# A change to a kernel

A Trainium2 kernel in raw Bass. Each change is traced through the code before it is run; then its result is given, and at the end why.

## The inputs

The reference program's inputs, by name, type and shape:

~~~text
L0_attn_a_x: float32 [2, 2048, 256]
L0_attn_a_Wq: float32 [256, 1024]
L0_attn_a_Wk: float32 [256, 1024]
L0_attn_a_Wv: float32 [256, 1024]
L0_attn_a_Wo: float32 [1024, 256]
L0_attn_a_bo: float32 [256]
L0_attn_b_W_q: float32 [256, 256]
L0_attn_b_W_k: float32 [256, 256]
L0_attn_b_W_v: float32 [256, 256]
L0_attn_b_W_o: float32 [256, 256]
L0_attn_b_log_c: float32 []
L0_attn_b_beta: float32 []
L0_attn_b_attention_bias: float32 []
L0_ffn_W_lin: float32 [256, 256]
L0_ffn_b_lin: float32 [256]
L0_ffn_gate_w: float32 [8, 256]
L0_ffn_left: float32 [8, 256, 4]
L0_ffn_right: float32 [8, 4, 256]
~~~

## The kernel

This version passes the check below. Parts that the changes do not touch are left out, as marked.

~~~python
from contextlib import ExitStack
import concourse.bass as bass
from concourse import mybir
F32 = mybir.dt.float32
F32R = mybir.dt.float32r
BF16 = mybir.dt.bfloat16
U32 = mybir.dt.uint32
ALU = mybir.AluOpType
ACT = mybir.ActivationFunctionType
AX = mybir.AxisListType
P = 128
BATCH, SEQ, D = 2, 2048, 256
TB = SEQ // P
NT = BATCH * TB
KC = D // P
LN_EPS = 1e-5
BANK = 512
class Env:
    pass
def make_env(nc, ctx):
    e = Env()
    e.ctx = ctx
    e.X = ctx.enter_context(nc.sbuf_tensor("X", [P, NT, D], F32))
# ... lines 24 to 30 left out
def stage_load(nc, env, x):
    with ExitStack() as ctx:
# ... lines 33 to 37 left out
        def _(sp):
            for q in range(4):
                sl = slice(q * NT // 4, (q + 1) * NT // 4)
                sp.dma_start(env.X[:, sl, :], xv[:, sl, :]).then_inc(x_loaded, 16)
            sp.wait_ge(x_loaded, 64)
# ... lines 43 to 52 left out
def stage_ln_stats(nc, env, name):
    with ExitStack() as ctx:
# ... lines 55 to 57 left out
        step = env.ctx.enter_context(nc.semaphore(f"{name}_step"))
        var_done = env.ctx.enter_context(nc.semaphore(f"{name}_var_done"))
        std_done = env.ctx.enter_context(nc.semaphore(f"{name}_std_done"))
        block = ctx.enter_context(nc.Block())
        @block.vector
        def _(dve):
            with dve.Fori(0, NT) as t:
                nc.vector.bn_stats(stats[:, bass.ds(t, 1), :].rearrange("p a s -> p (a s)"),
                                   env.X[:, bass.ds(t, 1), :].rearrange("p a d -> p (a d)")).then_inc(stats_done, 1)
            dve.wait_ge(stats_done, NT)
            m0, v0, m1, v1 = (stats[:, :, i] for i in (1, 2, 4, 5))
            nc.vector.tensor_tensor(tmp[:, 0, :], m0, m1, ALU.add).then_inc(step, 1)
            nc.vector.tensor_tensor(tmp[:, 1, :], m0, m1, ALU.subtract).then_inc(step, 1)
            nc.vector.tensor_tensor(tmp[:, 2, :], v0, v1, ALU.add).then_inc(step, 1)
            dve.wait_ge(step, 3)
            nc.vector.tensor_scalar(env.mean[:, :], tmp[:, 0, :], 0.5, None, ALU.mult).then_inc(step, 1)
            nc.vector.tensor_tensor(tmp[:, 3, :], tmp[:, 1, :], tmp[:, 1, :], ALU.mult).then_inc(step, 1)
            dve.wait_ge(step, 5)
            nc.vector.tensor_scalar(tmp[:, 3, :], tmp[:, 3, :], D / 4.0, None, ALU.mult).then_inc(step, 1)
            dve.wait_ge(step, 6)
            nc.vector.tensor_tensor(tmp[:, 0, :], tmp[:, 2, :], tmp[:, 3, :], ALU.add).then_inc(var_done, 1)
            dve.wait_ge(std_done, 1)
            nc.vector.reciprocal(env.rstd[:, :], tmp[:, 1, :]).then_inc(step, 1)
            dve.wait_ge(step, 7)
        @block.scalar
        def _(act):
            act.wait_ge(var_done, 1)
            nc.scalar.activation(tmp[:, 1, :], tmp[:, 0, :], ACT.Sqrt, bias=env.ln_eps[:, 0:1],
                                 scale=1.0 / D).then_inc(std_done, 1)
E, R = 8, 4
NB_OUT = D + E + E * R
def stage_ffn(nc, env, name, w_cat, right_aug, out=None):
    RA = E * R + 1
    with ExitStack() as ctx:
        def sb(n, shape, dt=F32):
            return ctx.enter_context(nc.sbuf_tensor(f"{name}_{n}", shape, dt))
        def sem(n):
            return env.ctx.enter_context(nc.semaphore(f"{name}_{n}"))
# ... lines 96 to 99 left out
        xnT = sb("xnT", [P, 2, D])
# ... lines 101 to 115 left out
        passed = sem("passed")
        block = ctx.enter_context(nc.Block())
        def ps_xT(j):
            return env.psum[:, j * BANK:j * BANK + D]
        def ps_joint(j, a, b):
            return env.psum[:, (2 + j) * BANK + a:(2 + j) * BANK + b]
        def ps_tlT(j):
            return env.psum[0:RA, (4 + j) * BANK:(4 + j) * BANK + P]
        def tile_of_X(t):
            return env.X[:, bass.ds(t, 1), :].rearrange("p a d -> p (a d)")
        @block.sync
        def _(sp):
            sp.dma_start(wc[:, :, :], w_cat.rearrange("(c p) n -> p c n", p=P)).then_inc(w_loaded, 16)
            sp.dma_start(ra[:, :], right_aug).then_inc(w_loaded, 16)
            if out is not None:
                ov = out.rearrange("(t p) d -> p t d", p=P)
                for q in range(8):
                    n = NT // 8
                    sp.wait_ge(x_added, (q + 1) * n)
                    sp.dma_start(ov[:, q * n:(q + 1) * n, :], env.X[:, q * n:(q + 1) * n, :]).then_inc(stored, 16)
                sp.wait_ge(stored, 16 * 8)
# ... lines 137 to 143 left out
        def _(dve):
            n_chain = [0]
            def link(ins, per_iter, i, k):
                ins.then_inc(chain, 1)
                dve.wait_ge(chain, i * per_iter + k)
                dve.sem_inc(passed, 1)
            def normalize(t, j, first=False):
                if not first:
# ... lines 152 to 157 left out
            def route(t, j):
                dve.wait_ge(joint_done, t + 1)
                nc.vector.reduce_max(nmax[:, j:j + 1], ps_joint(j, D, D + E), AX.X, negate=True).then_inc(max_done, 1)
# ... lines 161 to 171 left out
                nc.vector.tensor_tensor(tl[:, j, 0:E * R].rearrange("p (e r) -> p e r", r=R),
                                        ps_joint(j, D + E, NB_OUT).rearrange("p (e r) -> p e r", r=R),
                                        wgt[:, j, 2, :].unsqueeze(2).to_broadcast([P, E, R]),
                                        ALU.mult).then_inc(tl_done, 1)
            def add(t, j):
                dve.wait_ge(lora_done, t + 1)
                nc.vector.tensor_tensor(tile_of_X(t), ps_joint(j, 0, D), tile_of_X(t), ALU.add).then_inc(x_added, 1)
            for j in range(2):
                nc.vector.tensor_scalar(xn[:, j, :], env.X[:, j, :], env.mean[:, j:j + 1], env.rstd[:, j:j + 1],
                                        ALU.subtract, ALU.mult).then_inc(xn_done, 1)
            with dve.Fori(0, NT // 2 - 1) as pair:
# ... lines 183 to 188 left out
            for j in range(2):
                route(NT - 2 + j, j)
            for j in range(2):
                dve.wait_ge(lora_done, NT - 1 + j)
                nc.vector.tensor_tensor(env.X[:, NT - 2 + j, :], ps_joint(j, 0, D), env.X[:, NT - 2 + j, :],
                                        ALU.add).then_inc(x_added, 1)
            dve.wait_ge(x_added, NT)
        @block.scalar
        def _(act):
# ... lines 198 to 200 left out
            def exps(t, j):
                act.wait_ge(max_done, t + 1)
                nc.scalar.activation(prob[:, j, :], ps_joint(j, D, D + E), ACT.Exp, bias=nmax[:, j:j + 1],
# ... lines 204 to 207 left out
            nc.scalar.preload_act_table_set("exp_and_others")
            with act.Fori(0, NT // 2) as pair:
# ... lines 210 to 217 left out
        def _(pe):
# ... lines 219 to 232 left out
            def lora(t, j):
                pe.wait_ge(tl_done, t + 1)
                pe.sem_inc(passed, 1)
                nc.tensor.transpose(ps_tlT(j), tl[:, j, :], env.ident[:, :]).then_inc(tlT_done, 1)
                pe.wait_ge(tlT_copied, t + 1)
                nc.tensor.matmul(ps_joint(j, 0, D), tlT[:, j, :], ra[:, :], start=False, stop=True,
# ... lines 239 to 245 left out
            with pe.Fori(1, NT // 2) as pair:
# ... lines 247 to 256 left out
NIB = SEQ // IB
SCALE = DH ** -0.5
NEG = -1e30
def stage_attn_a(nc, env, wqk, wv, wo, bo, slopes):
    UNITS = 2 * TB
    chunks, evacs = [], []
    for u in range(UNITS):
        n = (u // 2 + 1) * P
        chunks.append([(a, min(a + 2 * BANK, n)) for a in range(0, n, 2 * BANK)])
# ... lines 266 to 274 left out
    def count(flags, upto):
        return sum(flags[:upto])
    n_dve = count(on_dve, NEV)
# ... lines 278 to 281 left out
    with ExitStack() as ctx:
        def sb(n, shape, dt=F32):
            return ctx.enter_context(nc.sbuf_tensor(f"a_{n}", shape, dt))
        def sem(n):
            return env.ctx.enter_context(nc.semaphore(f"a_{n}"))
        xn = sb("xn", [P, 4, D])
        xnT = sb("xnT", [P, KC, SEQ])
        wqk_sb = sb("wqk", [P, 2, 2, KC, 2, DH])
        wv_sb = sb("wv", [P, KC, 2 * DH])
        wo_sb = sb("wo", [P, D])
        bo_sb = sb("bo", [P, D])
        slope_sb = sb("slope", [P, HA])
        iota_j = sb("iota_j", [P, SEQ])
        bias = sb("bias", [P, 2, SEQ])
        mask = sb("mask", [P, P], BF16)
        q_st = sb("q_st", [P, 2, SEQ], F32R)
        k_hi = sb("k_hi", [P, 2, SEQ], F32R)
        k_lo = sb("k_lo", [P, 2, SEQ], F32R)
        v_sb = sb("v", [P, TB, 2 * DH])
        srow = sb("srow", [P, ROWS, SEQ])
# ... lines 302 to 314 left out
        scores_done, max_done, nmax_done = sem("scores_done"), sem("max_done"), sem("nmax_done")
        exp_done, zinv_done, zrep_done = sem("exp_done"), sem("zinv_done"), sem("zrep_done")
        probT_done, act_evac, dve_evac = sem("probT_done"), sem("act_evac"), sem("dve_evac")
        zT_done, zT_copied, av_done, oT_done = sem("zT_done"), sem("zT_copied"), sem("av_done"), sem("oT_done")
        op_done, x_added = sem("op_done"), sem("x_added")
        passed = sem("passed")
        block = ctx.enter_context(nc.Block())
        def bank(i, a=0, b=BANK):
            return env.psum[:, i * BANK + a:i * BANK + b]
        def ps_scores(c, width):
            return env.psum[:, (c % 2) * 2 * BANK:(c % 2) * 2 * BANK + width]
        def evacuate(eng, copy, u, g, dve_side):
            h, it = u % 2, u // 2
            il = it % 2
            for i, (a, z) in enumerate(evacs[u]):
# ... lines 330 to 332 left out
                eng.wait_ge(probT_done, g * NEV + e + 1)
                if it % 2 == 0 and i == 0 or (it % 2 == 0 and count(on_dve, e) == count(on_dve, evac0[u]) and dve_side):
                    if it >= 2:
                        eng.wait_ge(av_done, g * NIB + it // 2)
                    else:
                        eng.wait_ge(av_done, g * NIB)
# ... lines 339 to 341 left out
        def _(sp):
            sp.dma_start(bo_sb[:, :], bo.to_broadcast([P, D])).then_inc(consts, 16)
            sp.dma_start(slope_sb[:, :], slopes.to_broadcast([P, HA])).then_inc(consts, 16)
            with sp.Fori(0, BATCH) as b:
                with sp.Fori(0, PAIRS) as hp:
                    g = b * PAIRS + hp
                    sp.wait_ge(proj_done, g * NPROJ)
                    for h in range(2):
                        for c in range(2):
                            sp.dma_start(wqk_sb[:, h, :, :, c, :],
                                         wqk[bass.ds(hp * 2 + h, 1)].rearrange("a p t c d -> p (a t) c d")
                                         ).then_inc(w_loaded, 16)
                    sp.dma_start(wv_sb[:, :, :], wv[bass.ds(hp, 1)].rearrange("a p c d -> p (a c) d")).then_inc(w_loaded, 16)
                    sp.wait_ge(op_done, g * NIB)
                    sp.dma_start(wo_sb[:, :], wo[bass.ds(hp, 1)].rearrange("a p d -> p (a d)")).then_inc(wo_loaded, 16)
        @block.gpsimd
        def _(pool):
            pool.iota(iota_j[:, :], pattern=[[1, SEQ]], base=0, channel_multiplier=0,
# ... lines 360 to 365 left out
        def _(dve):
            dve.wait_ge(consts, 32)
            dve.wait_ge(iota_done, 1)
            with dve.Fori(0, BATCH) as b:
                with dve.Fori(0, TB // 4) as quad:
                    for j in range(4):
                        t = b * TB + quad * 4 + j
                        dve.wait_ge(xT_done, (b * TB + quad * 4) * 1)
                        xt = env.X[:, bass.ds(t, 1), :].rearrange("p a d -> p (a d)")
                        nc.vector.tensor_scalar(xn[:, j, :], xt, env.mean[:, bass.ds(t, 1)],
                                                env.rstd[:, bass.ds(t, 1)], ALU.subtract, ALU.mult).then_inc(xn_done, 1)
                    for j in range(4):
                        t = b * TB + quad * 4 + j
                        xt = env.X[:, bass.ds(t, 1), :].rearrange("p a d -> p (a d)")
                        dve.wait_ge(xn_done, t + 1)
                        nc.vector.tensor_tensor(xt, xt, bo_sb[:, :], ALU.add).then_inc(x_added, 1)
                with dve.Fori(0, PAIRS) as hp:
                    g = b * PAIRS + hp
                    added = b * TB + TB + g * NIB
                    for h in range(2):
                        dve.wait_ge(max_done, g * NCH)
                        nc.vector.tensor_scalar(bias[:, h, :], iota_j[:, :], slope_sb[:, bass.ds(hp * 2 + h, 1)],
                                                -1.0 / SCALE, ALU.mult, ALU.mult).then_inc(bias_done, 1)
                    for v in range(NQK):
                        blk, h, t = v // 4, v // 2 % 2, v % 2
                        cols = slice(blk * BANK, (blk + 1) * BANK)
# ... lines 392 to 400 left out
                    for s in range(STEPS):
                        u = s
                        if u < UNITS:
# ... lines 404 to 408 left out
                            for i, (a, z) in enumerate(chunks[u]):
                                dve.wait_ge(scores_done, g * NCH + chunk0[u] + i + 1)
                                dve.sem_inc(passed, 1)
                                nc.vector.tensor_tensor_reduce(
                                    out=srow[:, row, a:z], in0=ps_scores(chunk0[u] + i, z - a), in1=bias[:, h, a:z],
                                    scale=1.0, scalar=-3e38, op0=ALU.add, op1=ALU.max,
# ... lines 415 to 432 left out
                        for ib in range(NIB):
                            if av_step[ib] + 1 == s:
                                dve.wait_ge(av_done, g * NIB + ib + 1)
# ... lines 436 to 442 left out
                            if op_step[ib] + 1 == s:
                                dve.wait_ge(op_done, g * NIB + ib + 1)
                                dve.wait_ge(x_added, added + ib)
                                xt = env.X[:, bass.ds(b * TB + 2 * ib, 2), :].rearrange("p a d -> p (a d)")
# ... lines 447 to 451 left out
        def _(act):
            nc.scalar.preload_act_table_set("exp_and_others")
            with act.Fori(0, BATCH) as b:
                with act.Fori(0, TB // 4) as quad:
                    for c in range(KC):
                        k = (b * (TB // 4) + quad) * KC + c
                        act.wait_ge(xT_done, (b * TB + quad * 4 + 4))
                        nc.scalar.activation(xnT[:, c, bass.ds(quad * BANK, BANK)], bank(4 + c), ACT.Copy
                                             ).then_inc(xT_copied, 1)
                with act.Fori(0, PAIRS) as hp:
                    g = b * PAIRS + hp
                    act.wait_ge(av_done, g * NIB)
# ... lines 464 to 467 left out
                    act.wait_ge(scores_done, g * NCH)
                    for v in range(NQK):
                        blk, h, t = v // 4, v // 2 % 2, v % 2
                        cols = slice(blk * BANK, (blk + 1) * BANK)
# ... lines 472 to 474 left out
                    for s in range(STEPS):
                        if 0 <= s - 1 < UNITS:
# ... lines 477 to 479 left out
                            nc.scalar.activation(srow[:, u % ROWS, 0:n], srow[:, u % ROWS, 0:n], ACT.Exp,
                                                 bias=nmax[:, u:u + 1], scale=SCALE,
                                                 accum_out=zsum[:, u:u + 1]).then_inc(exp_done, 1)
                        for ib in range(NIB):
                            if av_step[ib] == s:
                                act.wait_ge(av_done, g * NIB + ib + 1)
                                act.wait_ge(oT_done, g * NIB + ib)
                                nc.scalar.activation(zT[:, :], bank(6 + ib % 2, IB, BANK), ACT.Copy).then_inc(zT_copied, 1)
# ... lines 488 to 490 left out
        def _(pe):
            pe.wait_ge(mask_done, 2)
            with pe.Fori(0, BATCH) as b:
                with pe.Fori(0, TB // 4) as quad:
# ... lines 495 to 502 left out
                pe.sem_inc(passed, 1)
                with pe.Fori(0, PAIRS) as hp:
# ... lines 505 to 514 left out
                    for v in range(NQK):
# ... lines 516 to 520 left out
                        for c in range(KC):
                            last = nc.tensor.matmul(bank((NV + v) % 4),
                                                    wqk_sb[:, h, t, c, :, :].rearrange("p a d -> p (a d)"),
                                                    xnT[:, c, blk * BANK:(blk + 1) * BANK],
# ... lines 525 to 527 left out
                    def scores(u):
                        it, h = u // 2, u % 2
                        rows = slice(it * P, (it + 1) * P)
                        for i, (a, z) in enumerate(chunks[u]):
# ... lines 532 to 534 left out
                            for s0 in range(a, z, BANK):
                                s1 = min(s0 + BANK, z)
                                o = ps_scores(c, 2 * BANK)[:, s0 - a:s1 - a]
# ... lines 538 to 544 left out
                            last.then_inc(scores_done, 1)
                    def transposes(u):
                        pe.wait_ge(exp_done, g * UNITS + u + 1)
                        for i, (a, z) in enumerate(evacs[u]):
                            e = evac0[u] + i
                            p = e - 2
                            if p >= 0:
                                if on_dve[p]:
                                    pe.wait_ge(dve_evac, g * n_dve + count(on_dve, p + 1))
                                else:
                                    pe.wait_ge(act_evac, g * n_act + p + 1 - count(on_dve, p + 1))
# ... lines 556 to 562 left out
                    def product_with_v(ib):
# ... lines 564 to 574 left out
                        pe.wait_ge(dve_evac, g * n_dve + count(on_dve, e))
                        pe.wait_ge(act_evac, g * n_act + e - count(on_dve, e))
# ... lines 577 to 582 left out
                        last.then_inc(av_done, 1)
# ... lines 584 to 602 left out
HB, DB = 16, 16
GUARD = 1e-5
FLOOR = 1e-12
AUG = DB + 2
SPLITS = 7
Q_PARTS, K_PARTS = "hmlhmhl", "hmlmhlh"
KST = SPLITS * AUG
# ... lines 610 to 628 stand in the diff
        w_in = y_ring[:, 3, 0:KC * 3 * D].rearrange("p (c n) -> p c n", c=KC)
        sq = a_ring[:, 0, 0:2 * 3 * D].rearrange("p (j n) -> p j n", j=2)
        osq = y_ring[:, 0:2, :].rearrange("p a n -> p (a n)")
        oT = y_ring[:, 2, 0:2 * D].rearrange("p (j n) -> p j n", j=2)
        wo_sb = y_ring[:, 3, 0:KC * D].rearrange("p (c n) -> p c n", c=KC)
        ra_rep = sb("ra_rep", [P, 2, SEQ])
        qT = sb("qT", [KST, 2, SEQ], BF16)
        kT = sb("kT", [KST, 2, SEQ], BF16)
        v_aug = sb("v_aug", [P, 2, TB, 32])
# ... lines 638 to 640 left out
        arr = sb("arr", [P, 4, TB * HB])
        o_sb = sb("o_sb", [P, BANK])
        zinv = sb("zinv", [P, TB])
        sc = sb("sc", [P, 24])
        NS_Q, E_K, EN_K, CAP_K = range(4)
        tmp = a_ring[:, 0, :].rearrange("p (i n) -> p i n", n=TB * HB)
        nsq = a_ring[:, 1, 0:3 * TB * HB].rearrange("p (i n) -> p i n", n=TB * HB)
        ons = a_ring[:, 2, 0:3 * TB * HB].rearrange("p (i n) -> p i n", n=TB * HB)
        raT = a_ring[:, 3, 0:2 * P].rearrange("p (c k) -> p c k", c=2)
# ... lines 650 to 656 stand in the diff
        block = ctx.enter_context(nc.Block())
        def bank(i, a=0, b=BANK):
            return env.psum[:, i * BANK + a:i * BANK + b]
        def half_ps(j):
            return env.psum[:, j * 2 * BANK:(j + 1) * 2 * BANK]
        (LOGC, BETA, C, SC, NEG_S, SHIFT, XMAX, ONE, MINUS1, C2, NEG_C) = range(11)
        def col(i, n=1):
# ... lines 664 to 679 stand in the diff
                sp.wait_ge(S["ra_stored"], (b + 1) * 16)
                def load_ra(h, j):
                    g = b * HB + h
                    if not (isinstance(h, int) and h < 2):
                        sp.wait_ge(S["scores_read"], (g - 1) * 2 * NCHK)
                    else:
                        sp.wait_ge(S["scores_read"], b * HB * 2 * NCHK)
                    src = ra_scratch[bass.ds(b, 1)].rearrange("a (t h) k -> (a h) t k", h=HB)[bass.ds(h, 1)]
                    sp.dma_start(ra_rep[:, j, :].rearrange("p (t k) -> p t k", k=P), src.to_broadcast([P, TB, P])
                                 ).then_inc(S[f"ra_loaded{j}"], 16)
                load_ra(0, 0)
                load_ra(1, 1)
                with sp.Fori(0, HB // 2 - 1) as i:
                    load_ra(i * 2 + 2, 0)
# ... lines 694 to 699 stand in the diff
            nc.gpsimd.memset(v_aug[:, :, :, :], 0.0).then_inc(S["zeroed"], 1)
# ... lines 701 to 713 stand in the diff
                def of(i):
                    return arr[:, i, :].rearrange("p (t h) -> p t h", h=HB)[:, :, bass.ds(h, 1)]
                def toks(i):
# ... lines 717 to 726 stand in the diff
                step(nc.gpsimd.memset(aug[:, 0, :, DB + 1:AUG], 1.0))
                step(nc.gpsimd.tensor_copy(aug[:, 1, :, 0:DB], toks(1)))
                step(nc.gpsimd.tensor_copy(aug[:, 1, :, DB:DB + 1], of(E_K)))
                step(nc.gpsimd.tensor_copy(aug[:, 1, :, DB + 1:AUG], of(EN_K)))
                sync()
                pool.wait_ge(S["grpT_done"], g * 4)
                pool.sem_inc(S["passed"], 1)
                a2 = aug[:, :, :, :].rearrange("p a t d -> p (a t) d")
                s2 = stack[:, :, :, :, :].rearrange("p a t s d -> p (a t) s d")
                for i in range(3):
                    step(nc.gpsimd.tensor_copy(s2[:, :, i, :], a2))
                    sync()
                    if i < 2:
                        step(nc.gpsimd.tensor_tensor(a2, a2, s2[:, :, i, :], ALU.subtract))
                        sync()
                for i, order in enumerate((Q_PARTS, K_PARTS)):
                    for n_s in range(3, SPLITS):
                        step(nc.gpsimd.tensor_copy(stack[:, i, :, n_s, :], stack[:, i, :, "hml".index(order[n_s]), :]))
# ... lines 745 to 758 stand in the diff
            def link(ins):
                n_chain[0] += 1
                ins.then_inc(S["chain"], 1)
                dve.wait_ge(S["chain"], n_chain[0])
            T = 11
            dve.sem_inc(S["sum_done"], A_RING)
            dve.wait_ge(S["scal_loaded"], 16)
            link(nc.vector.memset(col(ONE), 1.0))
            link(nc.vector.memset(col(MINUS1), -1.0))
# ... lines 768 to 787 left out
            link(nc.vector.tensor_scalar(col(NEG_S), col(T + 3), -1.0, None, ALU.mult))
            link(nc.vector.tensor_scalar(col(SHIFT), col(T + 3), MAX_DIST / 2, None, ALU.mult))
# ... lines 790 to 803 left out
            def t3(x):
                return x.rearrange("p t (h d) -> p t h d", d=DB)
            with dve.Fori(0, BATCH) as b:
                base[0], base[1] = b * FACTORS + n0, 0
                dve.wait_ge(S["x_added"], b * TB)
                for t in range(TB):
                    if t >= 4:
                        dve.wait_ge(S["xT_done"], b * TB + t - 3)
                    nc.vector.tensor_scalar(xn[:, t % 4, :], env.X[:, bass.ds(b * TB + t, 1), :].rearrange("p a d -> p (a d)"),
                                            env.mean[:, bass.ds(b * TB + t, 1)], env.rstd[:, bass.ds(b * TB + t, 1)],
                                            ALU.subtract, ALU.mult).then_inc(S["xn_done"], 1)
                nh = nsq.rearrange("p a (t h) -> p a t h", h=HB)
                for t in range(TB):
                    dve.wait_ge(S["sq_done"], b * TB + t + 1)
                    nc.vector.reduce_sum(nh[:, :, t, :], sq[:, t % 2, :].rearrange("p (a h d) -> p a h d", a=3, d=DB),
                                         AX.X).then_inc(S["nsq_done"], 1)
# ... lines 820 to 840 left out
                for i, f in enumerate((3, 4, 2)):
                    dst = tok[:, i, :, :].rearrange("p t n -> p (t n)").rearrange("p (n d) -> p n d", d=DB)
                    chained(nc.vector.tensor_tensor(dst, dst, tmp[:, f, :].unsqueeze(2).to_broadcast([P, TB * HB, DB]),
                                                    ALU.mult))
                dve.sem_inc(S["factors_done"], 1)
                def root_sum(g, k):
# ... lines 847 to 853 stand in the diff
                    dve.wait_ge(S["sum_done"], g * NCHK + k + 1)
                    for s in range(2):
                        dve.wait_ge(S["scores_done"], g * 2 * NCHK + 2 * k + s + 1)
                        nc.vector.scalar_tensor_tensor(out=a[:, s * HALF:(s + 1) * HALF],
                                                       in0=ra_rep[:, j, s * HALF:(s + 1) * HALF], scalar=cap[:, j, k:k + 1],
                                                       in1=half_ps(s), op0=ALU.min, op1=ALU.mult).then_inc(S["scores_read"], 1)
                def clamp(g, k):
                    a = a_ring[:, slot(A_RING, k), :]
                    dve.wait_ge(S["scores_read"], g * 2 * NCHK + 2 * k + 2)
                    nc.vector.tensor_scalar(a, a, 1.0, 1.0 + GUARD, ALU.add, ALU.max).then_inc(S["a_ready"], 1)
# ... lines 864 to 867 left out
                def out_copy(g):
                    dve.wait_ge(S["av_done"], av((g + 1) * NCHK))
                    dve.wait_ge(S["oT_done"], g)
                    nc.vector.tensor_copy(o_sb[:, :], out_bank(g_par)).then_inc(S["o_copied"], 1)
                def out_scale(g, h):
# ... lines 873 to 875 left out
                    nc.vector.reciprocal(z.unsqueeze(3), o[:, :, :, DB:DB + 1]).then_inc(S["arr_freed"], 1)
                    dve.wait_ge(S["arr_freed"], g + 1)
                    for i in range(4):
                        dst = t3(tok[:, 0, 4 * i:4 * i + 4, :])[:, :, bass.ds(h, 1), :].rearrange("p t a d -> p t (a d)")
                        last = nc.vector.tensor_tensor(dst, o[:, i, :, 0:DB],
                                                       z[:, i, :].unsqueeze(2).to_broadcast([P, 4, DB]), ALU.mult)
                        last.then_inc(S["o_done"], 1)
                def out_bank(par):
                    return bank(4 + par)
                for i in range(4):
                    group_copied(b * HB, i, 0)
                dve.wait_ge(S["grp_copied"], b * HB * 4 + 4)
                def head(h, j, first, last):
# ... lines 889 to 900 stand in the diff
                        if not first and k == 11:
                            out_scale(g - 1, h - 1)
# ... lines 903 to 908 stand in the diff
                    head(i * 2 + 2, 0, False, False)
                head(HB - 1, 1, False, True)
                g = b * HB + HB
                for k in range(NCHK - D_LAG, NCHK):
                    root_sum(g, k - NCHK)
                g_par = 1
                out_copy(g - 1)
                out_scale(g - 1, HB - 1)
                dve.wait_ge(S["o_done"], g * 4)
                o_all = tok[:, 0, :, :].rearrange("p t n -> p (t n)")
                dve.wait_ge(S["av_done"], av(g * NCHK))
                nc.vector.tensor_tensor(osq, o_all, o_all, ALU.mult).then_inc(S["osq_done"], 1)
                dve.wait_ge(S["osq_done"], b + 1)
                nc.vector.reduce_sum(ons[:, 0, :], osq.rearrange("p (n d) -> p n d", d=DB), AX.X).then_inc(S["osum_done"], 1)
                dve.wait_ge(S["oroot_done"], b + 1)
                chained(nc.vector.tensor_scalar(ons[:, 1, :], ons[:, 1, :], col(SC), 1e-30, ALU.mult, ALU.max))
                chained(nc.vector.reciprocal(ons[:, 0, :], ons[:, 1, :]))
                chained(nc.vector.tensor_scalar(ons[:, 1, :], ons[:, 0, :], col(XMAX), 1.0, ALU.mult, ALU.min))
                o3 = o_all.rearrange("p (n d) -> p n d", d=DB)
                nc.vector.tensor_tensor(o3, o3, ons[:, 1, :].unsqueeze(2).to_broadcast([P, TB * HB, DB]), ALU.mult
# ... lines 929 to 934 stand in the diff
                    chained(nc.vector.tensor_copy(col(T + 10), col(ONE)))
                assert base[1] == FACTORS, base[1]
                dve.wait_ge(S["x_added"], (b + 1) * TB)
        @block.scalar
        def _(act):
            act.wait_ge(S["gz_done"], 1)
            T = 11
            nc.scalar.activation(col(T + 2, 2), col(T, 2), ACT.Exp).then_inc(S["scal"], 1)
            act.wait_ge(S["scal"], 1)
            nc.scalar.activation(col(T + 4, 2), col(T + 2, 2), ACT.Ln, bias=col(ONE)).then_inc(S["scal"], 1)
            act.wait_ge(S["gz_done"], 2)
            nc.scalar.activation(col(SC), col(C), ACT.Sqrt).then_inc(S["scal"], 1)
            act.wait_ge(S["gz_done"], 3)
            nc.scalar.activation(col(T + 9), col(T + 7), ACT.Ln).then_inc(S["scal"], 1)
            with act.Fori(0, BATCH) as b:
                act.wait_ge(S["x_added"], b * TB)
                for q in range(TB // 4):
                    act.wait_ge(S["xT_done"], b * TB + 4 * q + 4)
                    for c in range(KC):
                        nc.scalar.activation(xnT[:, c, q * BANK:(q + 1) * BANK], bank(4 + c), ACT.Copy
                                             ).then_inc(S["xT_copied"], 1)
                for t in range(TB):
                    act.wait_ge(S["proj_done"], b * TB + t + 1)
                    ps = half_ps(t % 2)[:, 0:3 * D]
                    if t >= 2:
                        act.wait_ge(S["nsq_done"], b * TB + t - 1)
                    nc.scalar.activation(sq[:, t % 2, :], ps, ACT.Square).then_inc(S["sq_done"], 1)
                    nc.scalar.activation(tok[:, :, t, :], ps.rearrange("p (a n) -> p a n", a=3), ACT.Copy
                                         ).then_inc(S["tok_copied"], 1)
                act.wait_ge(S["nsq_done"], (b + 1) * TB)
                nc.scalar.activation(tmp[:, 0:3, :], nsq, ACT.Sqrt).then_inc(S["root_all"], 1)
                act.wait_ge(S["x_all"], b + 1)
                nc.scalar.activation(tmp[:, 3:5, :], tmp[:, 0:2, :], ACT.Tanh).then_inc(S["th_all"], 1)
# ... lines 968 to 1002 stand in the diff
                for t in range(TB):
                    act.wait_ge(S["loT_done"], b * TB + t + 1)
                    if t >= 2:
                        act.wait_ge(S["out_done"], b * TB + t - 1)
                    nc.scalar.activation(oT[:, t % 2, :], bank(t % 2, 0, D), ACT.Copy).then_inc(S["loT_copied"], 1)
        @block.tensor
        def _(pe):
            pe.sem_inc(S["av_done"], Y_RING)
            with pe.Fori(0, BATCH) as b:
# ... lines 1012 to 1021 left out
                for t in range(TB):
                    if t >= 2:
                        pe.wait_ge(S["tok_copied"], b * TB + t - 1)
                    for a, z in ((0, BANK), (BANK, 3 * D)):
# ... lines 1026 to 1044 left out
                def scores(g, k, j, first):
                    for s in range(2):
                        n = g * 2 * NCHK + 2 * k + s
                        if first and k == 0:
                            pe.wait_ge(S["scores_read"], g * 2 * NCHK)
                        elif k > 0:
                            pe.wait_ge(S["scores_read"], n - 1)
                        else:
                            pe.wait_ge(S["scores_read"], g * 2 * NCHK - (1 - s))
                        for i in range(2):
                            cs = slice(s * HALF + i * BANK, s * HALF + (i + 1) * BANK)
                            last = nc.tensor.matmul(half_ps(s)[:, i * BANK:(i + 1) * BANK], kT[:, j, k * P:(k + 1) * P],
                                                    qT[:, j, cs], start=True, stop=True)
                        last.then_inc(S["scores_done"], 1)
# ... lines 1059 to 1068 stand in the diff
                    return g_first[0] if g_first[0] is not None else g - 1
                g_first = [None]
                def out_transposes(g):
                    pe.wait_ge(S["o_copied"], g + 1)
                    for c in range(4):
                        last = nc.tensor.transpose(bank(6, c * P, (c + 1) * P), o_sb[:, c * P:(c + 1) * P], env.ident[:, :])
                    last.then_inc(S["oT_done"], 1)
                for i in range(4):
                    group(b * HB, i, 0)
                pe.wait_ge(S["grp_copied"], b * HB * 4 + 4)
                def head(h, j, first, last):
                    g = b * HB + h
                    for k in range(NCHK):
                        scores(g, k, j, first)
                        if k >= AV_LAG:
                            g_first[0] = b * HB if first else None
                            product(g, k - AV_LAG, j)
                            g_first[0] = None
                        elif not first:
                            product(g - 1, k + NCHK - AV_LAG, 1 - j)
                        if not first and k == 10:
                            out_transposes(g - 1)
                        if not last and 12 <= k < 16:
                            if k == 12:
                                pe.wait_ge(S["o_done"], g * 4)
                                pe.wait_ge(S["scores_read"], g * 2 * NCHK)
                            group(g + 1, k - 12, 1 - j)
                    if not last:
                        pe.wait_ge(S["grp_copied"], (g + 2) * 4)
                        pe.sem_inc(S["passed"], 1)
                head(0, 0, True, False)
                with pe.Fori(0, HB // 2 - 1) as i:
                    head(i * 2 + 1, 1, False, False)
                    head(i * 2 + 2, 0, False, False)
                head(HB - 1, 1, False, True)
                g = b * HB + HB
                for k in range(NCHK - AV_LAG, NCHK):
# ... lines 1106 to 1109 left out
                for t in range(TB):
# ... lines 1111 to 1117 left out
                    if t >= 2:
                        pe.wait_ge(S["x_added"], b * TB + t - 1)
                    for c in range(KC):
                        last = nc.tensor.matmul(bank(2 + t % 2, 0, D), oT[:, t % 2, c * P:(c + 1) * P], wo_sb[:, c, :],
                                                start=(c == 0), stop=(c == KC - 1))
                    last.then_inc(S["out_done"], 1)
# ... lines 1124 to 1129 stand in the diff
        stage_ln_stats(nc, env, "ln0")
        stage_attn_a(nc, env, wqk, wv, wo, bo, slopes)
# ... lines 1132 to 1138 stand in the diff
    import numpy as np
    import concourse.bacc as _bacc
    from concourse.bass_utils import run_bass_kernel_spmd as _run
    i = {k[3:]: np.asarray(v) for k, v in inputs.items()}
    wqk = np.stack([i[n].reshape(KC, P, HA, DH).transpose(2, 1, 0, 3) for n in ("attn_a_Wq", "attn_a_Wk")], 2)
    base = np.float32((2.0 ** 8) ** (1.0 / HA))
    slopes = (np.float32(1.0) / base ** np.arange(1, HA + 1, dtype=np.float32)).reshape(1, HA)
    arrays = {
        "x": i["attn_a_x"].reshape(BATCH * SEQ, D),
        "wqk": wqk,
        "wv": i["attn_a_Wv"].reshape(KC, P, PAIRS, 2 * DH).transpose(2, 1, 0, 3),
        "wo": i["attn_a_Wo"].reshape(PAIRS, 2 * DH, D),
        "bo": i["attn_a_bo"].reshape(1, D),
        "slopes": slopes,
        "w_cat": np.concatenate([i["ffn_W_lin"].T, i["ffn_gate_w"].T, i["ffn_left"].transpose(1, 0, 2).reshape(D, E * R)], 1),
        "right_aug": np.concatenate([i["ffn_right"].reshape(E * R, D), i["ffn_b_lin"].reshape(1, D)], 0),
        "w_qkv": np.concatenate([i["attn_b_W_q"].T, i["attn_b_W_k"].T, i["attn_b_W_v"].T], 1),
        "w_o": i["attn_b_W_o"].T,
# ... lines 1157 to 1160 left out
    for name, a in arrays.items():
        a = np.ascontiguousarray(a)
        fed[f"in_{name}_dram"] = a
        args[name] = nc.dram_tensor(f"in_{name}_dram", a.shape, F32, kind="ExternalInput").ap()
    args["out"] = nc.dram_tensor("out_0_dram", (BATCH * SEQ, D), F32, kind="ExternalOutput").ap()
    program(nc, **args)
    r = _run(nc, [fed], core_ids=[0])
    return r.results[0]["out_0_dram"].reshape(BATCH, SEQ, D)
~~~

## The check

Each version is built for the chip and then run in the instruction-level simulator with its race detector on. The run must end, and the outputs must be finite and agree with the reference within bounds. A version can fail by a data race, a semaphore race, a deadlock, NaN or inf, wrong values, a read of memory that it has not written, or a refusal by the build. The simulator fills memory that was never written with NaN and refuses most reads of bytes that still belong to an earlier tile.

## Change 1, to the kernel above

~~~diff
--- before.py
+++ after.py
@@ -610,19 +610,21 @@
 COLS = SEQ
 NCHK = TB
 HALF = COLS // 2
-A_RING, Y_RING = 4, 4
+A_RING, Y_RING = 4, 8
 BATCHED = 4
-AV_LAG = 6
+SQUARES = "PDAAPDDAPDAAPDDA"
+AV_LAG = Y_RING + 1
 D_LAG = 4
 MAX_DIST = 14.4
-def stage_attn_b(nc, env, w_qkv, w_o, scalars, ra_scratch):
+def stage_attn_b(nc, env, w_qkv, w_o, scalars, ra_scratch, x_scratch):
     with ExitStack() as ctx:
         def sb(n, shape, dt=F32):
             return ctx.enter_context(nc.sbuf_tensor(f"b_{n}", shape, dt))
         def sem(n):
             return env.ctx.enter_context(nc.semaphore(f"b_{n}"))
         tok = sb("tok", [P, 3, TB, D])
-        y_ring = sb("y_ring", [P, Y_RING, COLS])
+        y_ring = sb("y_ring", [P, Y_RING // 2, COLS])
+        x_ring = env.X[:, :, :].rearrange("p t d -> p (t d)").rearrange("p (s n) -> p s n", n=COLS)
         a_ring = sb("a_ring", [P, A_RING, COLS])
         xnT = y_ring[:, 0:KC, :]
         xn = y_ring[:, 2, :].rearrange("p (j d) -> p j d", d=D)[:, 0:4, :]
@@ -650,7 +652,7 @@
         names = ("scal_loaded scal chain w_loaded wo_loaded zeroed xn_done xT_done xT_copied proj_done tok_copied "
                  "sq_done nsq_done root_all x_all th_all ra_done raT_done raT_copied ra_stored ra_loaded0 ra_loaded1 factors_done "
                  "pool_step stack_done grpT_done grp_copied "
-                 "scores_done scores_read a_ready sq_chunk root_done sum_done ln_done w_done av_done "
+                 "x_saved x_back v_ready scores_done scores_read a_ready sq_A sq_D sq_P root_done sum_done ln_done w_done av_done "
                  "o_copied oT_done o_done osq_done osum_done oroot_done o_scaled loT_done loT_copied out_done "
                  "x_added gz_done arr_freed passed").split()
         S = {n: sem(n) for n in names}
@@ -664,16 +666,32 @@
             return sc[:, i:i + n]
         def slot(ring, k):
             return k % ring
+        def y_slot(k):
+            s = k % Y_RING
+            return y_ring[:, s, :] if s < Y_RING // 2 else x_ring[:, s - Y_RING // 2, :]
         def av(n):
             return n + Y_RING
         def summed(n):
             return n + A_RING
+        def squared(g, k):
+            return g * SQUARES.count(SQUARES[k]) + SQUARES[:k].count(SQUARES[k])
+        def square_by(eng, engine, name, g, k):
+            if SQUARES[k] != name:
+                return
+            eng.wait_ge(S["a_ready"], g * NCHK + k + 1)
+            eng.wait_ge(S["av_done"], g * NCHK + k + 1)
+            a = a_ring[:, slot(A_RING, k), :]
+            engine.tensor_tensor(y_slot(k), a, a, ALU.mult).then_inc(S["sq_" + name], 1)
         @block.sync
         def _(sp):
             sp.dma_start(sc[:, LOGC:BETA + 1], scalars.to_broadcast([P, 2])).then_inc(S["scal_loaded"], 16)
             with sp.Fori(0, BATCH) as b:
                 sp.wait_ge(S["x_added"], b * TB)
                 sp.dma_start(w_in, w_qkv.rearrange("(c p) n -> p c n", p=P)).then_inc(S["w_loaded"], 16)
+                xs = x_scratch.rearrange("(t p) d -> p t d", p=P)
+                for q in range(4):
+                    ts = slice(q * NT // 4, (q + 1) * NT // 4)
+                    sp.dma_start(xs[:, ts, :], env.X[:, ts, :]).then_inc(S["x_saved"], 16)
                 sp.wait_ge(S["raT_copied"], b + 1)
                 sp.dma_start(ra_scratch[bass.ds(b, 1)].rearrange("a (c p) k -> p (a c) k", p=P), raT
                              ).then_inc(S["ra_stored"], 16)
@@ -694,6 +712,12 @@
                     load_ra(i * 2 + 3, 1)
                 sp.wait_ge(S["av_done"], av((b + 1) * HB * NCHK))
                 sp.dma_start(wo_sb, w_o.rearrange("(c p) n -> p c n", p=P)).then_inc(S["wo_loaded"], 16)
+                sp.wait_ge(S["x_saved"], (b + 1) * 64)
+                for q in range(4):
+                    ts = slice(q * NT // 4, (q + 1) * NT // 4)
+                    sp.dma_start(env.X[:, ts, :], xs[:, ts, :]).then_inc(S["x_back"], 16)
+                sp.wait_ge(S["x_back"], (b + 1) * 64)
+                sp.sem_inc(S["passed"], 1)
         @block.gpsimd
         def _(pool):
             count = [0]
@@ -701,13 +725,18 @@
             pool.wait_ge(S["zeroed"], 1)
             nc.gpsimd.memset(v_aug[:, :, :, DB:DB + 1], 1.0).then_inc(S["zeroed"], 1)
             pool.wait_ge(S["zeroed"], 2)
-            PREP = 21
-            def prep(b, h, j):
+            PREP = 20
+            def prep(b, h, j, squares=False):
                 g = b * HB + h
+                todo = [k for k in range(NCHK) if SQUARES[k] == "P"] if squares else []
+                early = [k for k in todo if k < NCHK // 2 - 1]
+                every = PREP // (len(early) + 1)
                 n = [0]
                 def step(ins):
                     n[0] += 1
                     ins.then_inc(S["pool_step"], 1)
+                    if todo and todo[0] in early and n[0] % every == 0:
+                        square_by(pool, nc.gpsimd, "P", g - 1, todo.pop(0))
                 def sync():
                     pool.wait_ge(S["pool_step"], g * PREP + n[0])
                     pool.sem_inc(S["passed"], 1)
@@ -717,10 +746,8 @@
                     return tok[:, i, :, :].rearrange("p t (h d) -> p t h d", d=DB)[:, :, bass.ds(h, 1), :].rearrange(
                         "p t a d -> p t (a d)")
                 if not (isinstance(h, int) and h < 2):
-                    pool.wait_ge(S["av_done"], av((g - 1) * NCHK))
                     pool.wait_ge(S["scores_read"], (g - 1) * 2 * NCHK)
                     pool.sem_inc(S["passed"], 1)
-                step(nc.gpsimd.tensor_copy(v_aug[:, j, :, 0:DB], toks(2)))
                 step(nc.gpsimd.tensor_copy(cap[:, j, :].unsqueeze(2), of(CAP_K)))
                 step(nc.gpsimd.tensor_copy(aug[:, 0, :, 0:DB], toks(0)))
                 step(nc.gpsimd.tensor_copy(aug[:, 0, :, DB:DB + 1], of(NS_Q)))
@@ -745,14 +772,24 @@
                 sync()
                 assert n[0] == PREP, n[0]
                 pool.sem_inc(S["stack_done"], 1)
+                while todo:
+                    square_by(pool, nc.gpsimd, "P", g - 1, todo.pop(0))
+                if not (isinstance(h, int) and h < 2):
+                    pool.wait_ge(S["av_done"], av((g - 1) * NCHK))
+                    pool.sem_inc(S["passed"], 1)
+                nc.gpsimd.tensor_copy(v_aug[:, j, :, 0:DB], toks(2)).then_inc(S["v_ready"], 1)
             with pool.Fori(0, BATCH) as b:
                 pool.wait_ge(S["factors_done"], b + 1)
                 pool.sem_inc(S["passed"], 1)
                 prep(b, 0, 0)
-                prep(b, 1, 1)
+                pool.wait_ge(S["x_saved"], (b + 1) * 64)
+                pool.sem_inc(S["passed"], 1)
+                prep(b, 1, 1, squares=True)
                 with pool.Fori(0, HB // 2 - 1) as i:
-                    prep(b, i * 2 + 2, 0)
-                    prep(b, i * 2 + 3, 1)
+                    prep(b, i * 2 + 2, 0, squares=True)
+                    prep(b, i * 2 + 3, 1, squares=True)
+                for k in range(NCHK):
+                    square_by(pool, nc.gpsimd, "P", b * HB + HB - 1, k)
         @block.vector
         def _(dve):
             n_chain = [0]
@@ -847,7 +884,7 @@
                     n = g * NCHK + k
                     dve.wait_ge(S["root_done"], n + 1)
                     kk = k % NCHK
-                    y = y_ring[:, slot(Y_RING, kk), :]
+                    y = y_slot(kk)
                     nc.vector.tensor_tensor(y, a_ring[:, slot(A_RING, kk), :], y, ALU.add).then_inc(S["sum_done"], 1)
                 def argument(g, k, j):
                     a = a_ring[:, slot(A_RING, k), :]
@@ -889,12 +926,13 @@
                     nonlocal g_par
                     g = b * HB + h
                     dve.wait_ge(S[f"ra_loaded{j}"], (g - j) * 8 + 16)
-                    dve.wait_ge(S["pool_step"], g * 21 + 21)
+                    dve.wait_ge(S["pool_step"], g * 20 + 20)
                     for k in range(NCHK):
                         if k >= D_LAG or not first:
                             root_sum(g, k - D_LAG)
                         argument(g, k, j)
                         clamp(g, k)
+                        square_by(dve, nc.vector, "D", g, k)
                         if not first and k == 9:
                             g_par = 1 - j
                             out_copy(g - 1)
@@ -903,6 +941,7 @@
                         if not last and 12 <= k < 16:
                             group_copied(g + 1, k - 12, 1 - j)
                 g_par = 0
+                dve.wait_ge(S["x_saved"], (b + 1) * 64)
                 head(0, 0, True, False)
                 with dve.Fori(0, HB // 2 - 1) as i:
                     head(i * 2 + 1, 1, False, False)
@@ -929,6 +968,7 @@
                                         ).then_inc(S["o_scaled"], 1)
                 for t in range(TB):
                     dve.wait_ge(S["out_done"], b * TB + t + 1)
+                    dve.wait_ge(S["x_back"], (b + 1) * 64)
                     xt = env.X[:, bass.ds(b * TB + t, 1), :].rearrange("p a d -> p (a d)")
                     nc.vector.tensor_tensor(xt, bank(2 + t % 2, 0, D), xt, ALU.add).then_inc(S["x_added"], 1)
                 while base[1] < FACTORS:
@@ -968,35 +1008,45 @@
                 act.wait_ge(S["raT_done"], b + 1)
                 nc.scalar.activation(raT, bank(6, 0, 2 * P).rearrange("p (c k) -> p c k", c=2), ACT.Copy
                                      ).then_inc(S["raT_copied"], 1)
-                def head(g):
-                    for n in range(NCHK // BATCHED):
-                        ks = list(range(n * BATCHED, (n + 1) * BATCHED))
-                        def y(k):
-                            return y_ring[:, slot(Y_RING, k), :]
-                        def square(k):
-                            act.wait_ge(S["a_ready"], g * NCHK + k + 1)
-                            act.wait_ge(S["av_done"], g * NCHK + k + 1)
-                            nc.scalar.activation(y(k), a_ring[:, slot(A_RING, k), :], ACT.Square).then_inc(S["sq_chunk"], 1)
-                        def root(k):
-                            act.wait_ge(S["sq_chunk"], g * NCHK + k + 1)
-                            nc.scalar.activation(y(k), y(k), ACT.Sqrt, bias=col(MINUS1)).then_inc(S["root_done"], 1)
-                        def log(k):
-                            act.wait_ge(S["sum_done"], summed(g * NCHK + k + 1))
-                            nc.scalar.activation(y(k), y(k), ACT.Ln).then_inc(S["ln_done"], 1)
-                        def weight(k):
-                            act.wait_ge(S["ln_done"], g * NCHK + k + 1)
-                            nc.scalar.activation(y(k), y(k), ACT.Exp, bias=col(SHIFT), scale=col(NEG_S)
-                                                 ).then_inc(S["w_done"], 1)
-                        for first, second in ((square, root), (log, weight)):
-                            if first is log:
-                                nc.scalar.preload_act_table_set("natural_log_exp_and_others")
-                            for i, k in enumerate(ks):
-                                first(k)
-                                if i:
-                                    second(ks[i - 1])
-                            second(ks[-1])
-                with act.Fori(0, HB) as h:
-                    head(b * HB + h)
+                def square(g, k):
+                    if SQUARES[k] != "A":
+                        return
+                    act.wait_ge(S["a_ready"], g * NCHK + k + 1)
+                    act.wait_ge(S["av_done"], g * NCHK + k + 1)
+                    nc.scalar.activation(y_slot(k), a_ring[:, slot(A_RING, k), :], ACT.Square).then_inc(S["sq_A"], 1)
+                def root(g, k):
+                    act.wait_ge(S["sq_" + SQUARES[k]], squared(g, k) + 1)
+                    nc.scalar.activation(y_slot(k), y_slot(k), ACT.Sqrt, bias=col(MINUS1)).then_inc(S["root_done"], 1)
+                def log(g, k):
+                    act.wait_ge(S["sum_done"], summed(g * NCHK + k + 1))
+                    nc.scalar.activation(y_slot(k), y_slot(k), ACT.Ln).then_inc(S["ln_done"], 1)
+                def weight(g, k):
+                    act.wait_ge(S["ln_done"], g * NCHK + k + 1)
+                    nc.scalar.activation(y_slot(k), y_slot(k), ACT.Exp, bias=col(SHIFT), scale=col(NEG_S)
+                                         ).then_inc(S["w_done"], 1)
+                def batch(first, second, g, n):
+                    ks = range(n * BATCHED, (n + 1) * BATCHED)
+                    for k in ks:
+                        first(g, k)
+                        if k > ks[0]:
+                            second(g, k - 1)
+                    second(g, ks[-1])
+                def roots(g, n):
+                    batch(square, root, g, n)
+                def weights(g, n):
+                    nc.scalar.preload_act_table_set("natural_log_exp_and_others")
+                    batch(log, weight, g, n)
+                NB = NCHK // BATCHED
+                act.wait_ge(S["x_saved"], (b + 1) * 64)
+                roots(b * HB, 0)
+                with act.Fori(0, HB - 1) as h:
+                    for n in range(NB):
+                        roots(b * HB + h + (n + 1) // NB, (n + 1) % NB)
+                        weights(b * HB + h, n)
+                for n in range(NB):
+                    if n + 1 < NB:
+                        roots(b * HB + HB - 1, n + 1)
+                    weights(b * HB + HB - 1, n)
                 g = b * HB + HB
                 act.wait_ge(S["osum_done"], b + 1)
                 nc.scalar.activation(ons[:, 1, :], ons[:, 0, :], ACT.Sqrt).then_inc(S["oroot_done"], 1)
@@ -1059,10 +1109,11 @@
                 def product(g, k, j):
                     pe.wait_ge(S["w_done"], g * NCHK + k + 1)
                     if k == 0:
+                        pe.wait_ge(S["v_ready"], g + 1)
                         pe.wait_ge(S["o_copied"], g_before(g))
                     for i in range(4):
                         last = nc.tensor.matmul(bank(4 + j)[32 * i:32 * i + 32, :], v_aug[:, j, k, :],
-                                                y_ring[:, slot(Y_RING, k), i * BANK:(i + 1) * BANK],
+                                                y_slot(k)[:, i * BANK:(i + 1) * BANK],
                                                 start=(k == 0), stop=(k == NCHK - 1), skip_group_check=True)
                     last.then_inc(S["av_done"], 1)
                 def g_before(g):
@@ -1124,6 +1175,7 @@
                 pe.wait_ge(S["x_added"], (b + 1) * TB)
 def program(nc, x, wqk, wv, wo, bo, slopes, w_cat, right_aug, w_qkv, w_o, scalars, out):
     ra_scratch = nc.dram_tensor("ra_scratch", (BATCH, TB * HB, P), F32).ap()
+    x_scratch = nc.dram_tensor("x_scratch", (BATCH * SEQ, D), F32).ap()
     with ExitStack() as ctx:
         env = make_env(nc, ctx)
         stage_load(nc, env, x)
@@ -1132,7 +1184,7 @@
         stage_ln_stats(nc, env, "ln1")
         stage_ffn(nc, env, "ffn0", w_cat, right_aug)
         stage_ln_stats(nc, env, "ln2")
-        stage_attn_b(nc, env, w_qkv, w_o, scalars, ra_scratch)
+        stage_attn_b(nc, env, w_qkv, w_o, scalars, ra_scratch, x_scratch)
         stage_ln_stats(nc, env, "ln3")
         stage_ffn(nc, env, "ffn1", w_cat, right_aug, out=out)
 def kernel(**inputs):
~~~

### Trace

1. Hunks in order.
 - Constants: `Y_RING` goes 4→8, `SQUARES` is added, and `AV_LAG` goes 6→9. `y_ring` keeps 4 physical slots; `x_ring` views `env.X`.
 - Semaphores: `x_saved`, `x_back`, `v_ready`, `sq_A/D/P` are added and `sq_chunk` goes.
 - Helpers: `y_slot`, `squared`, `square_by`.
 - SP: X is saved to `x_scratch` and restored per batch.
 - Pool: `PREP` goes 21→20, pool squares are woven in, and the `v_aug` copy moves to the end of `prep` with `v_ready`.
 - DVE: `y_slot`, `pool_step` waits of 20, D squares, and `x_saved`/`x_back` waits.
 - ACT: roots run one batch of four ahead of weights.
 - PE: `v_ready` wait and `y_slot`.
 - Program: one more DRAM tensor.

2. Shapes. `env.X` holds NT*D = 32*256 = 8192 floats per partition, which is four slots of 2048. `y_ring[:, 3, ...]` still exists, since the tensor keeps Y_RING//2 = 4 slots, so SBUF does not grow. The semaphore list has 55 names in this stage, 5 more than before. The other printed stages hold 2 to 29 each, so 256 is not near; that is the core's count, of which some are reserved.

3. `PREP`. The steps are cap, aug toks(0), NS_Q, memset, toks(1), E_K and EN_K = 7. The split loop gives 3 copies + 2 subtracts = 5, making 12, and the replicas are 2*4 = 8, making 20. The assert holds, and DVE's `g * 20 + 20` agrees.

4. Counts of squares. P is 0,4,8,12 (4); D is 1,5,6,9,13,14 (6); A is 2,3,7,10,11,15 (6). `squared(g, k)+1` for g=1, k=9 is 6+3+1 = 10: six from head 0, then 1, 5, 6, 9. Each semaphore has one incrementing engine in k order, so the wait names the right square.

5. Ring reuse. PE preloads `av_done` with 8. A square waits for 16g+k+1, so 16g+k-7 products are done, the last being absolute chunk k-8, which held the same slot. At g=0, k=8 that is product 0. `root_sum(g, -4)` takes kk=12, and 16 is a multiple of 8, so slots agree across heads.

6. Does `a_ring` stay safe with three squarers? Slot k is rewritten by `argument(k+4)` after the `sum_done` count that includes sum k. That sum waits `root_done`, and the root waits for `sq_P`, `sq_D` or `sq_A`. The reader is ordered whichever engine squares.

7. Is X saved before it is overwritten? Slots 4 to 7 are first written at k=4 to 7. ACT waits `x_saved` (b+1)*64 before `roots`, DVE before `head(0, ...)`, and Pool before `prep(b, 1, 1, squares=True)`. `prep(b, 0, 0)` has an empty `todo`. The wait is for the full 4*16; the Trainium skill's DMA page warns that a partial count can pass too early when several DMAs in flight share a semaphore. DVE's normalising reads of X precede through the `xn_done`, projection and `factors_done` chain.

8. Is the restore ordered? SP has waited for `av((b+1)*HB*NCHK)`, so every product has read its slot; earlier Exp, sum and square writes precede their product. SP waits `x_saved` before reading scratch. DVE waits `x_back` before each add. For b=1, SP waits `x_added` 16 before saving, and it had itself waited for `x_back` 64, so scratch is not overwritten under a read. Batch 1 tiles were restored in full before DVE normalises them.

9. `v_aug` no longer precedes `stack_done`. Pool waits `av((g-1)*NCHK)`, so head g-2, which used the same j, is finished before the copy. PE waits `v_ready` g+1 ahead of product 0 of head g; later products follow on PE. The fp32 weights are loaded by the matmul itself after that wait. This is a new stationary-operand dependency, and the wait covers it.

10. PE lag. In head g, steps k=0..8 issue products 7..15 of head g-1, and k=9..15 issue 0..6 of g; the tail range 7..15 completes the last head. `out_copy(g-1)` on DVE is at k=9, and product (g-1,15) is at PE k=8. `out_transposes` stays at k=10. Product (g,0) writes bank 4+j after `o_copied` ≥ g-1, while DVE reads bank 4+(1-j). No bank is shared.

11. Can a DVE square block what it waits for? Square 1 needs product (g-1,9), at PE k=2, whose scores need argument 1, already issued. Square 5 needs (g-1,13), at PE k=6, which needs argument 5. Square 9 needs product 1, at PE k=10 after scores(10), which needs argument 9. Product 1 stands before `out_transposes`, which waits for the later `out_copy`. Square 13 needs product 5, at PE k=14; `group(g+1, 1)` before it can depend at most on the copy of group 0, done at DVE k=12. Square 14 needs product 6, at PE k=15, before group 3; group 2 can depend on the copy made at k=13. All close.

12. ACT order is roots(g,1), weights(g,0), roots(g,2), weights(g,1), roots(g,3), weights(g,2), roots(g+1,0), weights(g,3). Square 11 needs product 3, from weights(g,0): earlier. Square 15 needs product 7, from weights(g,1): earlier. PE issues product 7 at k=0 of the next head, after argument 15 and the group copies at DVE k=12..15, none of which need root 15. Weights(g,1) need sums 4..7, made by DVE k=11. Weights(g-1,3) need sum (g-1,15), made at DVE k=3. For roots(g,0), square 3 needs product (g-1,11), from weights(g-1,2): earlier. The DVE wait at square 9 needs w(g,1), hence roots(g,1) and sums 0..2, all issued by DVE k=7.

13. Pool order. `early` is [0, 4] and `every` is 20//3 = 6, so square 0 comes after step 6 and square 4 after step 12 of `prep(g+1)`. Square 4 needs product (g-1,12), available from weights(g-1,3). That weight follows roots(g,0), whose P square is square 0, issued earlier on Pool. `stack_done` follows, then squares 8 and 12. Square 8 needs product 0, whose `v_ready` came from the previous prep. Square 12 needs product 4, at PE k=13, after group 0 at k=12, which needs only `stack_done`. The last head's squares are issued after the Pool loop, following v for head 15. No cycle.

14. Loop ends. ACT's Fori covers h=0..14 and rooted batch (15,0) on its last trip; the tail does roots 1..3 and weights 0..3. Pool covers 2*7 heads plus two.

15. Legality. Pool reads and writes only SBUF with its multiply, `a` twice and `y`. Each core uses its own 16 partitions, so the skill's GPSIMD warning about cross-core reads is not met. DVE's two inputs are the same tile, so the quadrants match. a ≥ 1+1e-5 keeps a²-1 positive in fp32, so Sqrt gets no negative.

16. Weighing: every suspicion closed. The riskiest new access is the restore of `env.X` over ring slots 4 to 7, closed by `sp.wait_ge(S["av_done"], av((b + 1) * HB * NCHK))` on one side and `dve.wait_ge(S["x_back"], (b + 1) * 64)` on the other. Some risk remains in the left-out PE group lines and in the long wait chain between Pool, DVE, ACT and PE. The forecast is a pass.

Verdict before the run: it passes the check (chance of passing: 84 in 100).

### Result

The version passed the check.

## Why change 1 passed

A near version deadlocked:

~~~text
DeadlockException: Deadlock detected!
simulate(): machine quiescent with 10 timeline(s) still parked — deadlock:
  Core 0: PE waits for PL, PL waits for PE.
  The program has branches, so an instruction said to be still to come may never run.
  Core 0: PE is stuck at I-7006 (RegisterAlu, just before kernel.py:1092): b_stack_done (Sem184) is 1 and must be >= 2. PL I-3781 (EventSemaphore, just before kernel.py:777) adds 1 on each pass of its loop, and PL is stuck in that loop at I-3860; 3 more instructions would add to it.
[cut]
~~~

From that version to this one:

~~~diff
--- before.py
+++ after.py
@@ -730,10 +730,11 @@
                 g = b * HB + h
                 todo = [k for k in range(NCHK) if SQUARES[k] == "P"] if squares else []
-                every = PREP // max(len(todo), 1)
+                early = [k for k in todo if k < NCHK // 2 - 1]
+                every = PREP // (len(early) + 1)
                 n = [0]
                 def step(ins):
                     n[0] += 1
                     ins.then_inc(S["pool_step"], 1)
-                    if todo and n[0] % every == 0:
+                    if todo and todo[0] in early and n[0] % every == 0:
                         square_by(pool, nc.gpsimd, "P", g - 1, todo.pop(0))
                 def sync():
@@ -772,10 +773,10 @@
                 assert n[0] == PREP, n[0]
                 pool.sem_inc(S["stack_done"], 1)
+                while todo:
+                    square_by(pool, nc.gpsimd, "P", g - 1, todo.pop(0))
                 if not (isinstance(h, int) and h < 2):
                     pool.wait_ge(S["av_done"], av((g - 1) * NCHK))
                     pool.sem_inc(S["passed"], 1)
                 nc.gpsimd.tensor_copy(v_aug[:, j, :, 0:DB], toks(2)).then_inc(S["v_ready"], 1)
-                while todo:
-                    square_by(pool, nc.gpsimd, "P", g - 1, todo.pop(0))
             with pool.Fori(0, BATCH) as b:
                 pool.wait_ge(S["factors_done"], b + 1)
~~~

The place most easily broken is Pool's prep for the next head, which also carries squares of the running head. `square_by` waits `av_done` for `g * NCHK + k + 1`. With the preload of 8, square 12 of head 0 needs 13, so products 0 to 4. PE issues product 4 at k=13, after `group(g + 1, k - 12, 1 - j)` at k=12. By then it has issued only products 0 to 3.

In the near version `every` was 20 // 4 = 5. All four P squares fell at steps 5, 10, 15 and 20, inside the prep and before `pool.sem_inc(S["stack_done"], 1)`. The message shows `b_stack_done` at 1 with 2 needed and PE and Pool waiting for each other. That fits the prep of head 1 held at square 12. The square is likely, since the message does not name it.

Here `early = [k for k in todo if k < NCHK // 2 - 1]` keeps only squares 0 and 4 inside, after steps 6 and 12. Squares 8 and 12 run in `while todo:` after `stack_done`. Square 4 needs the previous head's product 12, which PE issues at k=5. The deciding rule comes from the code: in-order queues must not make `stack_done` depend on a product that PE issues behind its own wait for it.

On a chip. No chip run of this version is shown, and a pass in the simulator leaves that open.

The trace in hindsight. The forecast was right. Step 13 decided it: it placed squares 0 and 4 before `stack_done`, 8 and 12 after, and saw product 4 at PE k=13 behind the group at k=12. One phrase there is false: group 0 "needs only `stack_done`". The printed code also waits `o_done` for `g * 4` and `scores_read` for `g * 2 * NCHK`. Neither closes a cycle, since `out_scale` runs at DVE k=11 before any wait for product 4.

Step 2's "256 is not near" was a guess over left-out semaphores; the message already numbers `b_stack_done` as Sem184. The passing build settles that doubt. Steps 11 and 13 rested partly on the left-out group lines, which the pass settles for the simulator.

To carry over. When work that waits on a consumer's progress is woven into a producer's preparation on an in-order queue, check for each piece whether the consumer reaches that progress before or after its own wait for the preparation.
